# Gated-scan attention and Hadamard SwiGLU feed-forward with normalized residuals, fp32

A Trainium2 kernel in Tile, and a series of changes to it. Each change is traced through the code, then its result is given.

The kernel runs four batches of 512 by 512 activations through a gated recurrence and a feed-forward layer, with every large product split by `ORDER` into seven block products whose sums gather in SBUF. TensorE multiplies into eight PSUM banks, ScalarE copies and applies activations, VectorE adds, scans and combines, and the SP and GpSimd queues move weights and scratch tensors. PE and SP follow the order of the code, while the other engines are ordered by tracked data dependencies, priorities and `tc.issue_after`. The deques `fill`, `acts` and `sums` and the dictionary `beside` hold postponed steps, which `run` and `seven` mostly issue between later products. The Hadamard transform is folded into W2 by `transform_high`, `butterfly_a`, `butterfly_b`, `low_pair` and `low_tile`.

## The reference

~~~python
import numpy as np
import jax
import jax.numpy as jnp
def _softmax(x, axis=-1):
    return jax.nn.softmax(x, axis=axis)
def _gelu(x):
    return jax.nn.gelu(x, approximate=True)
def _silu(x):
    return jax.nn.silu(x)
def _sigmoid(x):
    return jax.nn.sigmoid(x)
def _layernorm(x, axis=-1, eps=1e-05):
    m = jnp.mean(x, axis=axis, keepdims=True)
    v = jnp.var(x, axis=axis, keepdims=True)
    return (x - m) / jnp.sqrt(v + eps)
def _scatter_add(tgt, idx, src, axis=0):
    return tgt.at[idx].add(src)
def _segment_sum(src, seg, n):
    return jax.ops.segment_sum(src, seg, n)
kernel_name = 'mk_sandwich_d1_jaxref_r4_4b1031'
def setup_inputs(seed: int=0):
    np.random.seed(seed)
    _w = jnp.asarray
    def _L0_attn_setup():
        import jax, jax.numpy as jnp
        import numpy as np
        EPS = 1e-05
        key = jax.random.key(seed)
        ks = jax.random.split(key, 6)
        B, T, H = (4, 512, 512)
        scale = 2 ** (-2.5) * (6.0 / (H + H)) ** 0.5
        return {'hidden_states': jax.random.normal(ks[0], (B, T, H), dtype=jnp.float32), 'Wi': jax.random.normal(ks[1], (H, H), dtype=jnp.float32) * scale, 'Wf': jax.random.normal(ks[2], (H, H), dtype=jnp.float32) * scale, 'Wg': jax.random.normal(ks[3], (H, H), dtype=jnp.float32) * scale, 'Wo': jax.random.normal(ks[4], (H, H), dtype=jnp.float32) * scale, 'gnorm_w': jnp.ones((H,), dtype=jnp.float32)}
    _L0_attn_in = _L0_attn_setup()
    def _L0_ffn_setup():
        import jax, jax.numpy as jnp
        import numpy as np
        B, S, D, H = (4, 512, 512, 2048)
        def fwht(x):
            orig_shape = x.shape
            n = orig_shape[-1]
            x = x.reshape(-1, n)
            h = 1
            while h < n:
                xb = x.reshape(-1, n // (2 * h), 2, h)
                a = xb[:, :, 0, :]
                b = xb[:, :, 1, :]
                x = jnp.stack([a + b, a - b], axis=2).reshape(-1, n)
                h *= 2
            scale = jnp.asarray(1.0 / np.sqrt(n), dtype=x.dtype)
            return (x * scale).reshape(orig_shape)
        key = jax.random.key(seed)
        kx, k1, k2, k3 = jax.random.split(key, 4)
        x = jax.random.normal(kx, (B, S, D), dtype=jnp.float32)
        W1 = jax.random.normal(k1, (H, D), dtype=jnp.float32) * (1.0 / np.sqrt(D))
        W2 = jax.random.normal(k2, (D, H), dtype=jnp.float32) * (1.0 / np.sqrt(H))
        W3 = jax.random.normal(k3, (H, D), dtype=jnp.float32) * (1.0 / np.sqrt(D))
        return {'x': x, 'W1': W1, 'W2': W2, 'W3': W3}
    _L0_ffn_in = _L0_ffn_setup()
    _d = {'L0_attn_hidden_states': _L0_attn_in['hidden_states'], 'L0_attn_Wi': _L0_attn_in['Wi'], 'L0_attn_Wf': _L0_attn_in['Wf'], 'L0_attn_Wg': _L0_attn_in['Wg'], 'L0_attn_Wo': _L0_attn_in['Wo'], 'L0_attn_gnorm_w': _L0_attn_in['gnorm_w'], 'L0_ffn_W1': _L0_ffn_in['W1'], 'L0_ffn_W2': _L0_ffn_in['W2'], 'L0_ffn_W3': _L0_ffn_in['W3']}
    _x0 = _d['L0_attn_hidden_states']
    _d['L0_attn_hidden_states'] = jax.random.normal(jax.random.fold_in(jax.random.key(seed), 1), (4, 512, 512), dtype=_x0.dtype)
    del _x0
    return _d
def reference(L0_attn_hidden_states, L0_attn_Wi, L0_attn_Wf, L0_attn_Wg, L0_attn_Wo, L0_attn_gnorm_w, L0_ffn_W1, L0_ffn_W2, L0_ffn_W3):
    def _L0_attn_ref(hidden_states, Wi, Wf, Wg, Wo, gnorm_w):
        import jax, jax.numpy as jnp
        import numpy as np
        EPS = 1e-05
        i = jnp.einsum('bth,dh->btd', hidden_states, Wi)
        f = jnp.einsum('bth,dh->btd', hidden_states, Wf)
        g = jnp.einsum('bth,dh->btd', hidden_states, Wg)
        gate = jax.nn.sigmoid(f)
        v = jax.nn.silu(i) * (1.0 - gate)
        def combine(c1, c2):
            a1, b1 = c1
            a2, b2 = c2
            return (a1 * a2, a2 * b1 + b2)
        _, o = jax.lax.associative_scan(combine, (gate, v), axis=1)
        rms = o * jax.lax.rsqrt(jnp.mean(o * o, axis=-1, keepdims=True) + EPS)
        o = rms * gnorm_w * g * jax.nn.sigmoid(g)
        return jnp.einsum('btd,hd->bth', o, Wo)
    def _L0_ffn_ref(x, W1, W2, W3):
        import jax, jax.numpy as jnp
        import numpy as np
        B, S, D, H = (4, 512, 512, 2048)
        def fwht(x):
            orig_shape = x.shape
            n = orig_shape[-1]
            x = x.reshape(-1, n)
            h = 1
            while h < n:
                xb = x.reshape(-1, n // (2 * h), 2, h)
                a = xb[:, :, 0, :]
                b = xb[:, :, 1, :]
                x = jnp.stack([a + b, a - b], axis=2).reshape(-1, n)
                h *= 2
            scale = jnp.asarray(1.0 / np.sqrt(n), dtype=x.dtype)
            return (x * scale).reshape(orig_shape)
        up_gate = jnp.einsum('bsd,hd->bsh', x, W1)
        up_lin = jnp.einsum('bsd,hd->bsh', x, W3)
        hidden = jax.nn.silu(up_gate) * up_lin
        hidden = fwht(hidden)
        out = jnp.einsum('bsh,dh->bsd', hidden, W2)
        return out
    x = L0_attn_hidden_states
    x = x + _layernorm(_L0_attn_ref(_layernorm(x, axis=-1), L0_attn_Wi, L0_attn_Wf, L0_attn_Wg, L0_attn_Wo, L0_attn_gnorm_w), axis=-1)
    x = x + _layernorm(_L0_ffn_ref(_layernorm(x, axis=-1), L0_ffn_W1, L0_ffn_W2, L0_ffn_W3), axis=-1)
    return x
_drawn_inputs = setup_inputs
def setup_inputs(seed=0):
    import zlib
    import numpy as np
    out = dict(_drawn_inputs(seed))
    spreads = {'L0_attn_gnorm_w': (1.0, 0.2)}
    factors = {}
    for name, (base, spread) in spreads.items():
        noise = np.random.default_rng([zlib.crc32(name.encode()), seed]).standard_normal(out[name].shape)
        drawn = base * np.exp(spread * noise) if base else spread * noise
        out[name] = jnp.asarray(drawn.astype(out[name].dtype))
    for name, factor in factors.items():
        out[name] = (out[name] * factor).astype(out[name].dtype)
    return out
~~~

## The kernel

This version passes the check below.

~~~python
from collections import deque
from contextlib import ExitStack
from functools import partial
import concourse.bass as bass
import concourse.tile as tile
from concourse import mybir
from concourse.bass import ts
from concourse.masks import make_identity
from concourse._compat import with_exitstack
F32 = mybir.dt.float32
AF = mybir.ActivationFunctionType
ALU = mybir.AluOpType
P = 128
EPS = 1e-5
A11, A12, A21, A22, S1, S2, S4 = range(7)
S3 = A21
B11, B21, B22, B12, T1, T2, T4 = range(7)
T3 = B12
W2 = 0, 4, 5, 3, 6, 2, 1
ORDER = (
    ("P1", A11, B11, "X", True),
    ("P2", A12, B21, "Y", True),
    ("P6", S2, T2, "X", False),
    ("P5", S1, T1, "Z", True),
    ("P7", S3, T3, "X", False),
    ("P3", S4, B22, "Z", False),
    ("P4", A22, T4, "X", False),
)
@with_exitstack
def kernel_body(
    ctx: ExitStack,
    tc: tile.TileContext,
    x: bass.AP,
    wi: bass.AP,
    wf: bass.AP,
    wg: bass.AP,
    wo: bass.AP,
    gnorm: bass.AP,
    w1: bass.AP,
    w2: bass.AP,
    w3: bass.AP,
    had: bass.AP,
    out: bass.AP,
):
    nc = tc.nc
    B, T, D = x.shape
    FF = w1.shape[1]
    NT = T // P
    ND = D // P
    NF = FF // P
    NJ = NF // 2
    NU = NF // 2
    NS = 2
    H = T // 2
    URGENT, SOON = 400, 200
    assert B == 4 and T == 512 and D == 512
    const = ctx.enter_context(tc.tile_pool(name="const", bufs=1))
    xpool = ctx.enter_context(tc.tile_pool(name="x", bufs=3))
    stream = ctx.enter_context(tc.tile_pool(name="stream", bufs=5))
    stream2 = ctx.enter_context(tc.tile_pool(name="stream2", bufs=4))
    work = ctx.enter_context(tc.tile_pool(name="work", bufs=1))
    small = ctx.enter_context(tc.tile_pool(name="small", bufs=2))
    psum = ctx.enter_context(tc.tile_pool(name="psum", bufs=8, space=bass.MemoryType.PSUM))
    scratch = ctx.enter_context(
        tc.tile_pool(name="scratch", bufs=1, space=bass.MemoryType.DRAM)
    )
    ctx.enter_context(
        tc.manual_schedule(engines={mybir.EngineType.PE, mybir.EngineType.SP})
    )
    def bank(name):
        return psum.tile([P, 2, H], F32, tag="ps", name=name)
    fill = deque()
    def slot():
        if fill:
            make = fill.popleft()
            if make is not None:
                make()
    beside = {}
    acts = deque()
    sums = deque()
    pace = {}
    FULL, SLOW, NONE = (
        {"P2": a, "P7": b, "P3": c}
        for a, b, c in ((1, 1, 3), (0, 1, 1), (0, 0, 0))
    )
    pace.update(FULL)
    def run(products, dense):
        pieces = {0: 1, 2: 1, 3: 1, 5: 1, 6: 1} if dense else {0: 1, 3: 2}
        for k, make in enumerate(products):
            make()
            for _ in range(min(pieces.get(k, 0), len(acts))):
                with behind("copy"):
                    acts.popleft()()
            for other in beside.pop(k, ()):
                other()
            if dense or k in (1, 3, 5, 6):
                slot()
    def flush():
        while fill:
            slot()
    xs = {}
    def load_x(b):
        xs[b] = xpool.tile([P, NT, D], F32, tag="x", name=f"x_{b}")
        for i in range(NT):
            eng = nc.scalar if b == 0 else nc.sync
            eng.dma_start(out=xs[b][:, i, :], in_=x[b, ts(i, P), :])
    saved = {}
    def combine_left(t, eng, steps=(0, 1)):
        if 0 in steps:
            eng.tensor_add(t[:, S1], t[:, A21], t[:, A22])
            eng.tensor_sub(t[:, S2], t[:, S1], t[:, A11])
        if 1 not in steps:
            return
        eng.tensor_sub(t[:, S3], t[:, A11], t[:, A21])
        return eng.tensor_sub(t[:, S4], t[:, A12], t[:, S2])
    def combine_right(t, eng):
        eng.tensor_sub(t[:, T1], t[:, B12], t[:, B11])
        read["T2"] = eng.tensor_sub(t[:, T2], t[:, B22], t[:, T1])
        eng.tensor_sub(t[:, T3], t[:, B22], t[:, B12])
        eng.tensor_sub(t[:, T4], t[:, B21], t[:, T2])
    def kept(key, t):
        name = "_".join(map(str, key))
        saved[key] = scratch.tile([P, 7, H], F32, tag=name, name=f"s_{name}")
        nc.gpsimd.dma_start(out=saved[key], in_=t)
    def stream_tile(key, b, pool=stream):
        return pool.tile([P, 7, H], F32, tag="w", name="_".join(map(str, (*key, b))))
    def again(key, b, pool=stream):
        t = stream_tile(key, b, pool)
        nc.sync.dma_start(out=t, in_=saved[key])
        return t
    def weight(src, name, m, b):
        key = name, m
        if key in saved:
            return again(key, b).rearrange("p s (c f) -> p s c f", c=2)
        t = stream_tile(key, b)
        half = src.shape[1] // 2
        for h in range(2):
            cols = slice(h * half + m * P, h * half + (m + 1) * P)
            nc.sync.dma_start(
                out=t[:, 2 * h : 2 * h + 2].rearrange("p k (c f) -> p (k c) f", c=2),
                in_=src[:, cols].rearrange("(p c) f -> p c f", p=P),
            )
        uncombined.append((key, t))
        return t.rearrange("p s (c f) -> p s c f", c=2)
    uncombined = []
    def combine_weights(n=None, steps=(0, 1)):
        for _ in range(len(uncombined) if n is None else n):
            key, t = uncombined.pop(0)
            read["combined"] = combine_left(t, nc.vector, steps)
            if 1 in steps:
                kept(key, t)
            else:
                uncombined.append((key, t))
    attn_w, ffn_w = {}, {}
    def load_attn_w(b, u):
        if u < 2:
            attn_w[b, u] = weight(wi, "wi", u, b), weight(wf, "wf", u, b)
        else:
            attn_w[b, u] = weight(wg, "wg", 0, b), weight(wg, "wg", 1, b)
    def load_ffn_w(b, m):
        ffn_w[b, m] = weight(w1, "w1", m, b), weight(w3, "w3", m, b)
    h_sb = const.tile([P, P], F32, tag="had", name="had")
    nc.sync.dma_start(out=h_sb, in_=had)
    gn_sb = const.tile([P, ND], F32, tag="gn", name="gn")
    def load_constants():
        nc.gpsimd.dma_start(out=gn_sb, in_=gnorm.rearrange("(c p) -> p c", p=P))
    ident = const.tile([P, P], F32, tag="ident", name="ident")
    make_identity(nc, ident)
    half_t = const.tile([P, 1], F32, tag="half", name="half")
    nc.vector.memset(half_t, 0.5)
    power_t = const.tile([P, NT], F32, tag="power", name="power")
    nc.vector.memset(power_t, -0.5)
    ones_t = const.tile([P, 1], F32, tag="ones", name="ones")
    nc.vector.memset(ones_t, 1.0)
    read = {}
    def behind(what):
        return tc.issue_after(read[what].ins)
    def inverse_root(mv, eps, name):
        n = mv.shape[1]
        r = small.tile([P, n], F32, tag="rs", name=f"rs_{name}", bufs=8)
        if isinstance(eps, float):
            read["rs"] = nc.vector.tensor_scalar(r, mv[:, :, 1], eps, None, ALU.add)
        else:
            nc.vector.tensor_add(r, mv[:, :, 1], eps)
        read["power"] = nc.gpsimd.tensor_tensor(r, r, power_t[:, 0:n], ALU.pow)
        return r
    xns, xnd = {}, {}
    ON_TENSOR = ("a", 0), ("a", 1)
    def normalize_tiles(b, name, i0, n, later=False):
        if (name, b) not in xns:
            xns[name, b] = work.tile(
                [P, NT, D], F32, tag="wide", name=f"xn_{name}_{b}", bufs=3
            )
        t = xns[name, b]
        st = small.tile([P, n, 6], F32, tag=f"st{n}", name=f"st_{name}_{b}_{i0}")
        mv = small.tile([P, n, 2], F32, tag=f"mv{n}", name=f"mv_{name}_{b}_{i0}")
        for k in range(n):
            nc.vector.bn_stats(st[:, k, :], xs[b][:, i0 + k, :])
            nc.vector.bn_aggr(mv[:, k, :], st[:, k, :])
        r = inverse_root(mv, EPS, f"{name}_{b}_{i0}")
        nb = small.tile([P, n], F32, tag="nb", name=f"nb_{name}_{b}_{i0}", bufs=8)
        def bias():
            read["nb"] = nc.vector.scalar_tensor_tensor(
                nb, mv[:, :, 0], -1.0, r, ALU.mult, ALU.mult
            )
        if later != "bias":
            bias()
        def apply(tiles=range(n)):
            if later == "bias":
                bias()
            for k in tiles:
                x_t, to = xs[b][:, i0 + k, :], t[:, i0 + k, :]
                if (name, b) not in ON_TENSOR:
                    x_t = x_t.rearrange("p (i a c) -> p i c a", c=ND, a=32)
                    to = to.rearrange("p (i c a) -> p i c a", c=ND, a=32)
                read["xn"] = nc.scalar.activation(
                    to, x_t, AF.Identity, bias=nb[:, k : k + 1], scale=r[:, k : k + 1]
                )
            if (name, b) not in ON_TENSOR:
                if (name, b) not in xnd:
                    xnd[name, b] = scratch.tile(
                        [NT, P, D], F32, tag=f"xn_{name}_{b}", name=f"xnd_{name}_{b}"
                    )
                if tiles[-1] == n - 1:
                    nc.gpsimd.dma_start(
                        out=xnd[name, b][i0 : i0 + n].rearrange("t p d -> p t d"),
                        in_=t[:, i0 : i0 + n, :],
                    )
        if later:
            return apply
        apply()
    def normalize_first():
        for i in range(NT):
            with ExitStack() as order:
                if i:
                    order.enter_context(behind("rs" if i == 1 else "nb"))
                apply = normalize_tiles(0, "a", i, 1, "bias")
                if i == NT - 1:
                    return apply
                apply()
            read["xn", i] = read["xn"]
    class OutputNorm:
        def __init__(self, b, y, eps, name):
            self.b, self.y, self.eps, self.name = b, y, eps, name
            self.st = small.tile([P, NT, 2, 6], F32, tag="sto", name=f"st_{name}_{b}")
            self.mv = small.tile([P, NT, 2], F32, tag="mvo", name=f"mv_{name}_{b}")
        def quarter(self, i, j, tiles=(0, 1)):
            for t in tiles:
                nc.vector.bn_stats(
                    self.st[:, 2 * i + t, j, :], self.y[:, i, t, ts(j, H)]
                )
        def half(self, i, then, at_once=False):
            b, mv = self.b, self.mv[:, 2 * i : 2 * i + 2]
            eps = self.eps if isinstance(self.eps, float) else self.eps[b][:, 2 * i : 2 * i + 2]
            name = f"{self.name}_{b}_{i}"
            with tc.high_priority(offset=SOON * i):
                for t in range(2):
                    nc.vector.bn_aggr(mv[:, t, :], self.st[:, 2 * i + t])
                r = inverse_root(mv, eps, name)
                nm = small.tile([P, 2], F32, tag="nb", name=f"nm_{name}", bufs=8)
                self.last = nc.vector.tensor_scalar(nm, mv[:, :, 0], -1.0, None, ALU.mult)
            def residual(t):
                x_t = xs[b][:, 2 * i + t, :]
                nc.vector.scalar_tensor_tensor(
                    x_t, self.y[:, i, t, :], r[:, t : t + 1], x_t, ALU.mult, ALU.add
                )
            def piece(t):
                y_t = self.y[:, i, t, :]
                nc.scalar.activation(y_t, y_t, AF.Identity, bias=nm[:, t : t + 1])
                if at_once and t == 0:
                    return
                for k in range(2) if at_once else (t,):
                    then(partial(residual, k), k)
            for t in range(2):
                if at_once:
                    with tc.high_priority(offset=SOON * i):
                        piece(t)
                else:
                    acts.append(partial(piece, t))
    xts = {}
    def transposes(b, name):
        xn = xns.pop((name, b))
        xt = work.tile([P, 7, 2, H], F32, tag="xt", name=f"xt_{name}_{b}", bufs=2)
        xts[name, b] = xt
        pt = []
        def make(h):
            if h == 0:
                pt.extend(bank(f"pt_{name}_{b}_{c}") for c in range(ND))
            for i in range(2 * h, 2 * h + 2):
                for c in range(ND):
                    nc.tensor.transpose(pt[c][:, h, ts(i % 2, P)], xn[:, i, c::ND], ident)
            with tc.high_priority(offset=URGENT):
                for c in range(ND):
                    to = xt[:, (B11, B12)[h] if c < 2 else (B21, B22)[h], c % 2, :]
                    if c % 2 and (h == 0 or (name, b) == ("a", 0)):
                        read["first"] = nc.scalar.copy(to, pt[c][:, h, :])
                    else:
                        read["xt"] = nc.vector.tensor_copy(to, pt[c][:, h, :])
                if h:
                    combine_right(xt, nc.vector)
        return [partial(make, h) for h in range(2)]
    folds = {}
    def load_fold(b, name, tag="wide"):
        G = T // 64
        if tag == "ht":
            t = [
                work.tile([P, G, P], F32, tag=tag, name=f"fold_{name}_{b}_{h}", bufs=4)
                for h in range(2)
            ]
        else:
            both = work.tile([P, 2, G, P], F32, tag=tag, name=f"fold_{name}_{b}", bufs=3)
            t = [both[:, h] for h in range(2)]
        folds[name, b] = t
        rows = xnd[name, b].rearrange("t p d -> (t p) d")
        for h in range(2):
            for i in range(4):
                nc.sync.dma_start(
                    out=t[h][ts(i, 32)],
                    in_=rows[ts(h, H), ts(i, P)].rearrange("(g q) k -> q g k", q=32),
                )
    def transpose_fold(b, name):
        fold = folds.pop((name, b))
        xt = work.tile([P, 7, 2, H], F32, tag="xt", name=f"xt_{name}_{b}", bufs=2)
        xts[name, b] = xt
        def make(h):
            if h == 2:
                combine_right(xt, nc.vector)
                return
            for c in range(ND):
                to = xt[:, (B11, B12)[h] if c < 2 else (B21, B22)[h], c % 2]
                nc.vector.transpose(
                    to.rearrange("p (g q) -> p g q", q=32), fold[h][:, :, ts(c, 32)]
                )
        return [partial(make, h) for h in range(3)]
    def seven(name, multiply, quarter, done=None, add=False, by_tile=False):
        ps = {}
        def make(what, a, bb, which, first):
            if first:
                ps[which] = bank(f"{which}_{name}")
            multiply(ps[which], a, bb, first)
            split = by_tile and what == "P4"
            q = {"P1": (0, 0), "P5": (1, 1), "P6": (0, 1), "P2": (0, 0), "P7": (1, 1),
                 "P3": (0, 1), "P4": (1, 0)}[what]
            to = quarter(*q)
            with tc.high_priority(offset=URGENT):
                if split:
                    for t in range(2):
                        nc.vector.tensor_add(to[:, t], ps[which][:, t], to[:, t])
                        done(*q, t)
                elif what in ("P2", "P7", "P3") or add:
                    read[what] = nc.vector.tensor_add(to, ps[which], to)
                else:
                    read["copy"] = nc.scalar.copy(to, ps[which])
            if what in ("P2", "P7", "P3", "P4") and done is not None and not split:
                done(*q)
            if what in ("P2", "P7", "P3") and not by_tile:
                for _ in range(min(pace[what], len(sums))):
                    with tc.issue_after(read[what].ins):
                        sums.popleft()()
        return [partial(make, *step) for step in ORDER]
    def project(ws, xt, name, after, dense=False):
        d = work.tile([P, 2, 2, T], F32, tag="d", name=f"d_{name}", bufs=2)
        def multiply(ps, a, bb, first):
            for n, w in enumerate(ws):
                for c in range(2):
                    nc.tensor.matmul(
                        ps[:, n, :], w[:, a, c, :], xt[:, bb, c, :],
                        start=first and n == 0 and c == 0, stop=c == 1,
                        skip_group_check=True,
                    )
        def done(i, j):
            if (i, j) == (1, 0):
                after(d)
        run(seven(name, multiply, lambda i, j: d[:, :, i, ts(j, H)], done), dense)
    def into_left(t, a, b2, c=None):
        to = t[:, 0:4] if c is None else t[:, 0:4, c]
        nc.vector.tensor_mul(
            to.rearrange("p (t k) f -> p k t f", t=2),
            a.rearrange("p k (t f) -> p k t f", t=2),
            b2.rearrange("p k (t f) -> p k t f", t=2),
        )
    os_, ogs, ves = {}, {}, {}
    def attn_unit(b, u, dense=False):
        def gates(d):
            v, gate = d[:, 0], d[:, 1]
            nc.scalar.activation(gate, gate, AF.Tanh, scale=0.5)
            nc.scalar.activation(v, v, AF.Silu)
            nc.vector.scalar_tensor_tensor(v, gate, 1.0, v, ALU.subtract, ALU.mult)
            nc.scalar.activation(gate, gate, AF.Identity, bias=half_t, scale=0.5)
            if u == 0:
                os_[b] = work.tile([P, 2, 2, T], F32, tag="o", name=f"o_{b}")
            def scan(h):
                nc.vector.tensor_tensor_scan(
                    os_[b][:, u, h, :], gate[:, h, :], v[:, h, :], 0.0, ALU.mult, ALU.add
                )
            def second():
                with behind("P7"), tc.high_priority(offset=URGENT):
                    scan(1)
            scan(0)
            beside.setdefault(4, []).append(second)
        def output_gate(d):
            o = os_[b]
            og = work.tile([P, 7, 2, H], F32, tag="og", name=f"og_{b}")
            for m in range(2):
                nc.scalar.activation(d[:, m], d[:, m], AF.Silu)
                with tc.high_priority(offset=SOON if b == 1 else 0):
                    into_left(og, o[:, m], d[:, m], m)
            with tc.high_priority(offset=SOON if b == 1 else 0):
                combine_left(og, nc.vector)
            ogs[b] = og
            def square(m):
                nc.scalar.activation(o[:, m], o[:, m], AF.Square)
                if m:
                    nc.vector.tensor_add(o[:, 0], o[:, 0], o[:, 1])
                    nc.vector.tensor_add(o[:, 0, 0], o[:, 0, 0], o[:, 0, 1])
            acts.insert(1, partial(square, 1))
            acts.appendleft(partial(square, 0))
        project(
            attn_w.pop((b, u)), xts["a", b], f"a_{b}_{u}", gates if u < 2 else output_gate,
            dense,
        )
    def squares(b):
        o = os_.pop(b)
        ss = psum.tile([P, NT], F32, tag="ps", name=f"ss_{b}")
        for i in range(NT):
            nc.tensor.matmul(
                ss[:, i : i + 1], o[:, 0, 0, ts(i, P)], ones_t, start=True, stop=True
            )
        ves[b] = small.tile([P, NT], F32, tag="ve", name=f"ve_{b}")
        nc.vector.tensor_scalar(ves[b], ss, EPS / D, 4 * EPS * EPS, ALU.mult, ALU.add)
    wo_t = {}
    def attn_out(b):
        y = {}
        w = wo_t[0] if b < 3 else [again(("wo", c), b, stream2) for c in range(2)]
        def multiply(ps, a, bb, first):
            og = ogs[b]
            if not y:
                y[0] = work.tile([P, 2, 2, D], F32, tag="wide", name=f"y_{b}", bufs=3)
            for t in range(2):
                for c in range(2):
                    nc.tensor.matmul(
                        ps[:, t, :], og[:, a, c, ts(t, P)], w[c][:, bb, :],
                        start=first and t == 0 and c == 0, stop=c == 1,
                        skip_group_check=True,
                    )
        def done(i, j):
            with tc.high_priority(offset=SOON):
                if (i, j) == (0, 0):
                    y[1] = OutputNorm(b, y[0], ves, "y")
                sums.append(partial(y[1].quarter, i, j))
                def norm(residual, t):
                    sums.append(residual)
                    if t == 0:
                        return
                    def scales():
                        apply = normalize_tiles(b, "f", 2 * i, 2, True)
                        acts.extend(partial(apply, range(t, t + 1)) for t in range(2))
                    sums.append(scales)
                if j == 1 - i:
                    sums.append(partial(y[1].half, i, norm))
        steps = seven(f"y_{b}", multiply, lambda i, j: y[0][:, i, :, ts(j, H)], done)
        return steps[:4] + [partial(squares, b)] + steps[4:]
    hts, outs = {}, {}
    def ffn_unit(b, m, dense=False):
        def hidden(d):
            nc.scalar.activation(d[:, 0], d[:, 0], AF.Silu)
            ht = work.tile([P, 7, H], F32, tag="ht", name=f"ht_{b}_{m}", bufs=4)
            into_left(ht, d[:, 0], d[:, 1])
            combine_left(ht, nc.vector)
            hts[b, m] = ht
        project(ffn_w.pop((b, m)), xts["f", b], f"f_{b}_{m}", hidden, dense)
    down_w = {}
    def load_down_w(b, part):
        for m in range(part * NS, (part + 1) * NS):
            down_w[b, m] = again(("w2", m), b, stream2)
    def ffn_out(b, part):
        ms = range(part * NS, (part + 1) * NS)
        w = {m: down_w.pop((b, m)) for m in ms}
        def multiply(ps, a, bb, first):
            if b not in outs:
                outs[b] = work.tile([P, 2, 2, D], F32, tag="wide", name=f"f_{b}", bufs=3)
            for t in range(2):
                for m in ms:
                    nc.tensor.matmul(
                        ps[:, t, :], hts[b, m][:, a, ts(t, P)], w[m][:, W2[bb], :],
                        start=first and t == 0 and m == ms[0], stop=m == ms[-1],
                        skip_group_check=True,
                    )
        norm = {}
        end = b == B - 1 and ms[-1] == NU - 1
        held = []
        def done(i, j, tile=None):
            if not norm:
                norm[0] = OutputNorm(b, outs[b], EPS, "f")
            def store(residual, t):
                if not end:
                    sums.append(residual)
                    if t:
                        sums.append(partial(stores, range(2 * i, 2 * i + 2)))
                    return
                held.append(residual)
                if len(held) == NT:
                    with tc.issue_after(norm[0].last.ins):
                        for make in held:
                            make()
                    stores(range(NT))
            def stores(tiles):
                for t in tiles:
                    if b < B - 1:
                        eng = nc.gpsimd
                    else:
                        eng = nc.scalar if t == NT - 2 else nc.sync
                    eng.dma_start(out=out[b, ts(t, P), :], in_=xs[b][:, t, :])
            if not end:
                sums.append(partial(norm[0].quarter, i, j))
                if j == 1 - i:
                    sums.append(partial(norm[0].half, i, store))
                return
            with tc.high_priority(offset=SOON * i):
                norm[0].quarter(i, j, (0, 1) if tile is None else (tile,))
            if j == 1 - i and tile != 0:
                norm[0].half(i, store, True)
        return seven(
            f"po_{b}_{part}", multiply, lambda i, j: outs[b][:, i, :, ts(j, H)],
            done if ms[-1] == NU - 1 else None, add=part > 0, by_tile=end,
        )
    def load_wo():
        w = [stream_tile(("wo", c), 0, stream2) for c in range(2)]
        for c in range(2):
            for k, blocks in enumerate(((B11, B12), (B21, B22))):
                row = (2 * k + c) * P
                nc.sync.dma_start(
                    out=w[c][:, blocks[0] : blocks[1] + 1 : blocks[1] - blocks[0]],
                    in_=wo[row : row + P].rearrange("p (n f) -> p n f", n=2),
                )
        return w
    def prepare_wo(w):
        for c in range(2):
            for k, blocks in enumerate(((B11, B12), (B21, B22))):
                t = w[c][:, blocks[0] : blocks[1] + 1 : blocks[1] - blocks[0]]
                g = gn_sb[:, 2 * k + c : 2 * k + c + 1]
                nc.vector.tensor_scalar(t, t, g, -1.0, ALU.mult, ALU.mult)
            combine_right(w[c], nc.vector)
            kept(("wo", c), w[c])
    w2_h = scratch.tile([P, NF, D], F32, tag="w2h", name="w2_h")
    w2_rows = w2.rearrange("(r p) f -> p r f", p=P)
    w2_p = []
    def chunks(j):
        r = NU * (j // 4) + j // 2 % 2 + 4 * (j % 2)
        return slice(r, r + 3, 2)
    def load_w2(pieces):
        for j in pieces:
            if j % 2:
                t = stream2.tile([P, 3, D], F32, tag="w", name=f"w2p_{j}")
            else:
                t = work.tile([P, 3, D], F32, tag="ht", name=f"w2p_{j}", bufs=4)
            rows = w2_rows[:, chunks(j), :]
            for k in ((0, 1), (1, 2)) if j == 0 else ((0, 2),):
                nc.sync.dma_start(out=t[:, k[0] : k[1], :], in_=rows[:, k[0] : k[1], :])
            w2_p.append(t)
    def transform_high(j, k):
        p = psum.tile([P, D], F32, tag="ps", name=f"h_{j}_{k}")
        t = w2_p[j]
        nc.tensor.matmul(p, h_sb, t[:, k, :], start=True, stop=True)
        nc.scalar.mul(t[:, k, :], p, 1.0 / FF**0.5)
    def butterfly_a(g):
        x, y = w2_p[2 * g], w2_p[2 * g + 1]
        nc.vector.tensor_add(x[:, 2], x[:, 0], y[:, 0])
        nc.vector.tensor_sub(y[:, 0], x[:, 0], y[:, 0])
        nc.vector.tensor_add(x[:, 0], x[:, 1], y[:, 1])
        nc.vector.tensor_sub(y[:, 1], x[:, 1], y[:, 1])
    def butterfly_b(g):
        x, y = w2_p[2 * g], w2_p[2 * g + 1]
        nc.vector.tensor_add(x[:, 1], x[:, 2], x[:, 0])
        nc.vector.tensor_sub(x[:, 2], x[:, 2], x[:, 0])
        nc.vector.tensor_sub(y[:, 2], y[:, 0], y[:, 1])
        nc.vector.tensor_add(y[:, 1], y[:, 0], y[:, 1])
        for k, t in enumerate((x, y)):
            nc.gpsimd.dma_start(out=w2_h[:, chunks(2 * g + k), :], in_=t[:, 1:3])
    low_w = {}
    def load_low(p):
        ms = range(p * NS, (p + 1) * NS)
        if p == 1:
            pair = work.tile([P, NS, 7, H], F32, tag="og", name="w2_23")
            tiles = [pair[:, k] for k in range(NS)]
        else:
            tiles = [stream_tile(("w2", m), 0, stream2) for m in ms]
        for n, k in ((1, 4), (0, 0)):
            for m, t in zip(ms, tiles):
                nc.sync.dma_start(
                    out=t[:, k : k + 2].rearrange("p k f -> p (k f)"),
                    in_=w2_h[:, n * NU + m, :],
                )
        for m, t in zip(ms, tiles):
            down_w[0, m] = low_w[m] = t
    def low_pair(p):
        x, y = (low_w[m] for m in range(p * NS, (p + 1) * NS))
        for k, to in ((4, 2), (0, 4)):
            nc.vector.tensor_add(x[:, to : to + 2], x[:, k : k + 2], y[:, k : k + 2])
            nc.vector.tensor_sub(y[:, to : to + 2], x[:, k : k + 2], y[:, k : k + 2])
    def low_tile(m):
        t = low_w[m]
        nc.vector.tensor_add(t[:, W2[B11]], t[:, 4], t[:, 2])
        nc.vector.tensor_sub(t[:, 4:6], t[:, 4:6], t[:, 2:4])
        nc.vector.scalar_tensor_tensor(
            t[:, W2[T2]], t[:, 3], -2.0, t[:, W2[B11]], ALU.mult, ALU.add
        )
        nc.scalar.mul(t[:, W2[T3]], t[:, 3], -2.0)
        nc.vector.tensor_sub(t[:, W2[T4]], t[:, W2[B21]], t[:, W2[T2]])
        nc.vector.tensor_sub(t[:, W2[T1]], t[:, W2[B22]], t[:, W2[T2]])
        kept(("w2", m), t)
    def low_step(k, what, make, at):
        def step():
            with behind(what):
                make(at)
        beside.setdefault(k, []).append(step)
    def warm_up():
        p = psum.tile([P, P], F32, tag="ps", name="warm")
        for _ in range(12):
            nc.tensor.matmul(p, ident, ident, start=True, stop=True)
    def high(j0, j1):
        return [partial(transform_high, j, k) for j in range(j0, j1) for k in range(2)]
    load_w2(range(0, 1))
    load_x(0)
    load_w2(range(1, 2))
    load_attn_w(0, 0)
    load_w2(range(2, 4))
    load_attn_w(0, 1)
    load_w2(range(4, 6))
    load_x(1)
    load_w2(range(6, NJ))
    load_attn_w(0, 2)
    warm_up()
    with tc.high_priority():
        last_tile = normalize_first()
    first, second = transposes(0, "a")
    with behind(("xn", 1)):
        for make in high(0, 1):
            make()
    with behind(("xn", 2)):
        first()
    with tc.high_priority(), behind("first"), behind("xt"):
        last_tile()
    with behind("xn"):
        for make in high(1, 2):
            make()
    later = uncombined[2:]
    del uncombined[2:]
    with behind("xt"):
        combine_weights(2, (0,))
    with behind("power"):
        load_constants()
    def second_half():
        second()
        with behind("T2"):
            combine_weights(2, (1,))
        uncombined.extend(later)
    fill.extend([second_half] + high(2, NJ))
    attn_unit(0, 0, True)
    with behind("P2"):
        combine_weights(2)
        for g in range(2):
            butterfly_a(g)
            butterfly_b(g)
    attn_unit(0, 1)
    with behind("P3"):
        with tc.high_priority(offset=URGENT):
            combine_weights(2)
        with tc.high_priority(offset=SOON):
            apply = [normalize_tiles(1, "a", i, 2, True) for i in (0, 2)]
    with behind("P2"):
        butterfly_a(2)
    wo_t[0] = load_wo()
    load_attn_w(1, 0)
    while fill:
        slot()
    def wo_behind_sum():
        with behind("P2"):
            prepare_wo(wo_t[0])
    def behind_copy(*makes):
        with behind("copy"):
            for make in makes:
                make()
    fill.extend([wo_behind_sum, partial(behind_copy, *apply)] + transposes(1, "a"))
    attn_unit(0, 2)
    load_x(2)
    load_attn_w(1, 1)
    def beside_copies(b, places):
        with behind("P7"):
            late = [normalize_tiles(b, "a", i, 2, True) for i in (0, 2)]
        for t, place in enumerate(places):
            yield place, partial(behind_copy, partial(late[t // 2], range(t % 2, t % 2 + 1)))
    def transpose_beside(b, name, places=((1, "P2"), (4, "P7"), (6, "P3"))):
        def step(make, what):
            with behind(what), tc.high_priority(offset=SOON):
                make()
        for make, (k, what) in zip(transpose_fold(b, name), places):
            beside.setdefault(k, []).append(partial(step, make, what))
    fill.extend([None] * 3 + attn_out(0))
    attn_unit(1, 0, True)
    load_attn_w(1, 2)
    for k, step in beside_copies(2, range(NT)):
        beside.setdefault(k, []).append(step)
    attn_unit(1, 1, True)
    load_fold(2, "a", "ht")
    load_attn_w(2, 0)
    transpose_beside(2, "a")
    pace.update(SLOW)
    attn_unit(1, 2)
    pace.update(FULL)
    pace["P2"] = 0
    load_attn_w(2, 1)
    fill.extend([None] * 3 + attn_out(1))
    for k, what, make, g in (
        (4, "P7", butterfly_b, 2), (5, "P3", butterfly_a, 3), (6, "P3", butterfly_b, 3)
    ):
        low_step(k, what, make, g)
    attn_unit(2, 0, True)
    load_attn_w(2, 2)
    def fold_beside():
        load_fold(0, "f", "ht")
        transpose_beside(0, "f", ((6, "P3"), (7, "P2"), (8, "P7")))
    beside.setdefault(2, []).append(fold_beside)
    pace.update(FULL)
    attn_unit(2, 1, True)
    load_ffn_w(0, 0)
    load_low(0)
    for k, to in ((7, 1), (8, 4)):
        beside.setdefault(to, []).extend(beside.pop(k))
    pace.update(NONE)
    attn_unit(2, 2)
    pace.update(SLOW)
    with behind("P7"):
        with tc.high_priority(offset=SOON + 100):
            combine_weights(2, (0,))
        with tc.high_priority(offset=SOON):
            combine_weights(2, (1,))
    LOW = {1: (0, "combined", 0), 3: (1, "P2", 2), 5: (2, "P2", 2), 6: (3, "P2", 2)}
    NEXT = (1, "f"), (3, "a"), (3, "f")
    for b in range(B):
        last = b == B - 1
        late = {}
        for m in range(NU):
            if b == 0 and m == 3:
                load_low(1)
            if b == 0 and m == 5:
                load_low(2)
            if m + 1 < NU:
                load_ffn_w(b, m + 1)
            if b == 0 and m == 5:
                load_low(3)
            if b == 0 and m in LOW:
                p, what, k = LOW[m]
                low_step(k, what, low_pair, p)
                for t in range(NS):
                    low_step(k + 1 + t, what, low_tile, NS * p + t)
            if m == 0 and b in (0, 2):
                fill.extend([None] * (4 if b else 2) + attn_out(2 if b == 0 else 3))
            if m and m % NS == 0:
                if last and m == NU - NS:
                    fill.extend([None] * 8)
                fill.extend([None] + ffn_out(b, m // NS - 1))
            if b and m % NS == 1:
                load_down_w(b, m // NS)
            if b == 1 and m == 3:
                load_x(3)
            if b == 1 and m == 4:
                late = dict(beside_copies(3, ((4, 3), (4, 5), (5, 0), (5, 3))))
            for (unit, k), step in late.items():
                if unit == m:
                    beside.setdefault(k, []).append(step)
            if m == 6 and not last:
                load_fold(*NEXT[b])
            if m == NU - 1 and not last:
                transpose_beside(*NEXT[b])
            ffn_unit(b, m)
            pace.update(FULL)
            with behind("P7"), tc.high_priority(offset=SOON):
                combine_weights()
        tail = ffn_out(b, NU // NS - 1)
        if b == 1:
            load_attn_w(3, 0)
            fill.extend([None] + tail)
            for u in range(3):
                if u < 2:
                    load_attn_w(3, u + 1)
                else:
                    load_ffn_w(2, 0)
                    transpose_beside(2, "f")
                if u == 1:
                    load_fold(2, "f", "ht")
                attn_unit(3, u)
        elif not last:
            load_ffn_w(b + 1, 0)
            fill.extend([None] + tail)
        else:
            fill.extend(tail)
            flush()
def kernel(**inputs):
    import numpy as _np
    import concourse.bacc as _bacc
    from concourse.bass_utils import run_bass_kernel_spmd as _run
    had = _np.ones((1, 1), _np.float32)
    while had.shape[0] < P:
        had = _np.block([[had, had], [had, -had]])
    given = {"x": inputs["L0_attn_hidden_states"]}
    for name in ("Wi", "Wf", "Wg", "Wo"):
        given[name] = _np.asarray(inputs[f"L0_attn_{name}"]).T
    given["gnorm"] = inputs["L0_attn_gnorm_w"]
    for name in ("W1", "W2", "W3"):
        given[name] = _np.asarray(inputs[f"L0_ffn_{name}"]).T
    given["had"] = had
    nc = _bacc.Bacc("TRN2", target_bir_lowering=False, num_devices=1)
    arrays, args = {}, []
    for name, a in given.items():
        a = _np.ascontiguousarray(a)
        arrays[f"in_{name}_dram"] = a
        args.append(
            nc.dram_tensor(f"in_{name}_dram", a.shape, mybir.dt.from_np(a.dtype), kind="ExternalInput").ap()
        )
    shape = tuple(inputs["L0_attn_hidden_states"].shape)
    args.append(nc.dram_tensor("out_0_dram", shape, F32, kind="ExternalOutput").ap())
    with tile.TileContext(nc) as tc:
        kernel_body(tc, *args)
    r = _run(nc, [arrays], core_ids=[0])
    return r.results[0]["out_0_dram"]
~~~

## The check

Each version is built for the chip and then run in the instruction-level simulator with its race detector on. The run must end, and the outputs must be finite and agree with the reference within bounds. A version can fail by a data race (a PSUM bank conflict among them), a semaphore race, a deadlock, NaN or inf, wrong values, a read of memory that it has not written, or a refusal by the build. The simulator fills memory that was never written with NaN and refuses most reads of bytes that still belong to an earlier tile. Tile gives a tile its slot at its first write; tiles of one tag take their slots in the order in which the code first writes them, while other ready work may be reordered; a deadlock over slots is found when the kernel is built.

## Change 1, to the kernel above

This one passes the check and is taken as given; a later change starts from it.

~~~diff
--- before.py
+++ after.py
@@ -657,6 +657,8 @@
         uncombined.extend(later)
     fill.extend([second_half] + high(2, NJ))
     attn_unit(0, 0, True)
+    with behind("P3"), tc.high_priority(offset=SOON):
+        apply = [normalize_tiles(1, "a", i, 2, True) for i in (0, 2)]
     with behind("P2"):
         combine_weights(2)
         for g in range(2):
~~~

## Change 2, on top of change 1

~~~diff
--- before.py
+++ after.py
@@ -185,7 +185,7 @@
         read["power"] = nc.gpsimd.tensor_tensor(r, r, power_t[:, 0:n], ALU.pow)
         return r
     xns, xnd = {}, {}
-    ON_TENSOR = ("a", 0), ("a", 1)
+    ON_TENSOR = (("a", 0),)
     def normalize_tiles(b, name, i0, n, later=False):
         if (name, b) not in xns:
             xns[name, b] = work.tile(
@@ -534,8 +534,8 @@
                     in_=wo[row : row + P].rearrange("p (n f) -> p n f", n=2),
                 )
         return w
-    def prepare_wo(w):
-        for c in range(2):
+    def prepare_wo(w, cs):
+        for c in cs:
             for k, blocks in enumerate(((B11, B12), (B21, B22))):
                 t = w[c][:, blocks[0] : blocks[1] + 1 : blocks[1] - blocks[0]]
                 g = gn_sb[:, 2 * k + c : 2 * k + c + 1]
@@ -664,26 +664,34 @@
         for g in range(2):
             butterfly_a(g)
             butterfly_b(g)
+    def behind_copy(*makes):
+        with behind("copy"):
+            for make in makes:
+                make()
+    for k, make in zip((0, 3), apply):
+        beside.setdefault(k, []).append(partial(behind_copy, make))
     attn_unit(0, 1)
-    with behind("P3"):
-        with tc.high_priority(offset=URGENT):
-            combine_weights(2)
-        with tc.high_priority(offset=SOON):
-            apply = [normalize_tiles(1, "a", i, 2, True) for i in (0, 2)]
+    with behind("P3"), tc.high_priority(offset=URGENT):
+        combine_weights(2)
     with behind("P2"):
         butterfly_a(2)
     wo_t[0] = load_wo()
     load_attn_w(1, 0)
+    load_fold(1, "a")
     while fill:
         slot()
-    def wo_behind_sum():
-        with behind("P2"):
-            prepare_wo(wo_t[0])
-    def behind_copy(*makes):
-        with behind("copy"):
-            for make in makes:
+    def wo_behind_sum(what, c):
+        with behind(what):
+            prepare_wo(wo_t[0], (c,))
+    def transpose_beside(b, name, places=((1, "P2"), (4, "P7"), (6, "P3"))):
+        def step(make, what):
+            with behind(what), tc.high_priority(offset=SOON):
                 make()
-    fill.extend([wo_behind_sum, partial(behind_copy, *apply)] + transposes(1, "a"))
+        for make, (k, what) in zip(transpose_fold(b, name), places):
+            beside.setdefault(k, []).append(partial(step, make, what))
+    transpose_beside(1, "a")
+    beside.setdefault(1, []).append(partial(wo_behind_sum, "P2", 0))
+    beside.setdefault(6, []).append(partial(wo_behind_sum, "P3", 1))
     attn_unit(0, 2)
     load_x(2)
     load_attn_w(1, 1)
@@ -692,12 +700,6 @@
             late = [normalize_tiles(b, "a", i, 2, True) for i in (0, 2)]
         for t, place in enumerate(places):
             yield place, partial(behind_copy, partial(late[t // 2], range(t % 2, t % 2 + 1)))
-    def transpose_beside(b, name, places=((1, "P2"), (4, "P7"), (6, "P3"))):
-        def step(make, what):
-            with behind(what), tc.high_priority(offset=SOON):
-                make()
-        for make, (k, what) in zip(transpose_fold(b, name), places):
-            beside.setdefault(k, []).append(partial(step, make, what))
     fill.extend([None] * 3 + attn_out(0))
     attn_unit(1, 0, True)
     load_attn_w(1, 2)
~~~

The change moves batch 1's attention-input transpose to the DRAM fold path, queues the earlier `apply` calls beside `attn_unit(0, 1)`, and splits `prepare_wo` into two steps. Two things are to be checked: whether the second-half scan waiting in `beside` is kept along with the new entries, and whether `load_fold(1, "a")` gets its "wide" slot and reads `xnd` after both stores.

`gates`, at product 6 of `attn_unit(0, 0, True)`, leaves `second` in `beside[4]`. The new loop does `beside.setdefault(k, []).append(...)` for keys 0 and 3 only. `attn_unit(0, 1)` therefore pops the `apply` for tiles 0–1 after product 0, the one for tiles 2–3 after product 3, and `second` after product 4. The u = 1 `second` is already in `beside[4]` when `transpose_beside(1, "a")` appends, so `attn_unit(0, 2)` issues both and all of `os_[0]` is written.

`xn_a_0`, `xn_a_1` and `fold_a_1` are the first three "wide" tiles, and `bufs=3`. Both `xnd` stores are written before `load_fold(1, "a")`, and the tracked dependency makes SP wait for their completion; the Trainium skill's page "DMA: Bandwidth & Descriptors" gives the completion semaphore as the order between DMAs.

The activation moves column 128i+4a+c to 128i+32c+a. The fold puts block i on partitions from 32i, and the 32 by 32 transpose of `ts(c, 32)` places column 4p+c on partition p, the weights' row order. Both `prepare_wo` parts run at products 1 and 6, before `attn_out(0)`.

Verdict: it passes the check.

Result: the version passed the check.

## Change 3, on top of change 2

~~~diff
--- before.py
+++ after.py
@@ -676,8 +676,8 @@
     with behind("P2"):
         butterfly_a(2)
     wo_t[0] = load_wo()
+    load_fold(1, "a")
     load_attn_w(1, 0)
-    load_fold(1, "a")
     while fill:
         slot()
     def wo_behind_sum(what, c):
@@ -689,7 +689,7 @@
                 make()
         for make, (k, what) in zip(transpose_fold(b, name), places):
             beside.setdefault(k, []).append(partial(step, make, what))
-    transpose_beside(1, "a")
+    transpose_beside(1, "a", ((4, "P7"), (5, "P3"), (6, "P3")))
     beside.setdefault(1, []).append(partial(wo_behind_sum, "P2", 0))
     beside.setdefault(6, []).append(partial(wo_behind_sum, "P3", 1))
     attn_unit(0, 2)
~~~

The change issues `load_fold(1, "a")` before `load_attn_w(1, 0)` and moves the fold's transpose steps to places 4, 5 and 6 of `attn_unit(0, 2)`. Two things are to be checked: whether the SP queue can pass the fold loads without blocking work they wait for, and whether all three steps fill `xts["a", 1]` before `attn_unit(1, 0, True)` reads it.

SP now meets `load_wo`, then the eight fold DMAs, then the two loads of `load_attn_w(1, 0)`. The fold loads wait for two GpSimd stores fed by the activations queued at products 0 and 3 of `attn_unit(0, 1)`. Those need `xs[1]`, whose load stands far ahead on SP, and the statistics issued after `attn_unit(0, 0, True)`. The weights of `attn_unit(0, 1)` are also ahead. `load_wo` waits only for pieces 1 and 3, freed by `butterfly_b(0)` and `butterfly_b(1)`. `fold_a_1` takes the third of three "wide" slots. The loads held behind the fold are first read by `attn_unit(1, 0, True)`, so nothing the fold waits for stands after it.

`transpose_beside` now appends to keys 4, 5 and 6. Key 4 already holds the u = 1 `second`, and the append keeps it. `attn_unit(0, 2)` pops all seven keys: after product 4 the step h = 0 writes B11 and B21, after product 5 h = 1 writes B12 and B22, and after product 6 `combine_right` forms T1 to T4. "P7" and "P3" are set by products 4 and 5 of this unit. All seven blocks of `xts["a", 1]` are written in code before `attn_unit(1, 0, True)`, whose matmuls wait on them as tracked dependencies.

Verdict: it passes the check.

Result: the version passed the check.

## Change 4, to the kernel above

~~~diff
--- before.py
+++ after.py
@@ -185,7 +185,7 @@
         read["power"] = nc.gpsimd.tensor_tensor(r, r, power_t[:, 0:n], ALU.pow)
         return r
     xns, xnd = {}, {}
-    ON_TENSOR = ("a", 0), ("a", 1)
+    ON_TENSOR = (("a", 0),)
     def normalize_tiles(b, name, i0, n, later=False):
         if (name, b) not in xns:
             xns[name, b] = work.tile(
~~~

The change removes `("a", 1)` from `ON_TENSOR`, so `normalize_tiles` writes batch 1's attention input through the rearranged views and also stores it to `xnd`. Two things are to be checked: whether the scratch tile `xnd["a", 1]` may be written with no later load, and whether the column order written to `xns["a", 1]` is the one that `transposes(1, "a")` reads with `c::ND`.

With `("a", 1)` gone, `apply` creates a DRAM tile under its own tag `xn_a_1` and stores `xnd` tiles 0–1 and 2–3 from GpSimd. No `load_fold(1, "a")` exists, so nothing reads it. The stores only read `xns["a", 1]` and prolong its "wide" slot until they complete. A scratch tile that is written and never loaded is legal, so this place holds.

The same branch rearranges the activation: source column 128i+4a+c goes to position 128i+32c+a. `transposes(1, "a")` still takes `xn[:, i, c::ND]`, so partition p of block c receives position 4p+c. For p = 0 and c = 1 that is position 1, which holds column 4. The weights are loaded by `rearrange("(p c) f -> p c f", p=P)`, so partition p of block c holds row 4p+c, here row 1.

Inside each group of 128 columns only a = 0, c = 0 and a = 31, c = 3 satisfy 4a+c = 32c+a; the other 126 meet the wrong weight row. All three projections of batch 1 contract mismatched columns, and the error passes through the scan and both layers into batch 1's output as finite but wrong numbers.

Verdict: it gives wrong values.

Result: the version gave wrong values.

~~~text
output 0 (4, 512, 512): relative error 5.300e-01 (under 2e-2 is asked for); farthest at (1, 80, 422): -6.124860763549805 for 2.8816874027252197
~~~
